# A change to a kernel

A Trainium2 kernel in Tile for eight cores. Each change is traced through the code before it is run; then its result is given, and at the end why.

## The inputs

From the reference program:

~~~python
kernel_name = 'mk_recurrent_d1_jaxref_r8_341a5f'
_drawn_inputs = setup_float32
def setup_float32(seed: int=0):
    np.random.seed(seed)
    _w = jnp.asarray
    def _L0_attn_setup():
        import jax, jax.numpy as jnp
        import numpy as np
        import math
        B, S, DM = (1, 256, 512)
        H, HKV, HD = (32, 8, 128)
        EPS = 1e-06
        NEG_INF = -1e+30
        def _alibi_slopes(n_heads: int) -> np.ndarray:
            start = 2 ** (-2 ** (-(math.log2(n_heads) - 3)))
            return np.array([start * start ** i for i in range(n_heads)], dtype=np.float32)
        def _rmsnorm(t, w):
            tf = t.astype(jnp.float32)
            inv = jax.lax.rsqrt(jnp.mean(tf * tf, axis=-1, keepdims=True) + EPS)
            return (tf * inv * w).astype(t.dtype)
        key = jax.random.key(0)
        ks = jax.random.split(key, 5)
        std = 0.02
        return {'x': jax.random.normal(ks[0], (B, S, DM), dtype=jnp.float32), 'Wq': jax.random.normal(ks[1], (H * HD, DM), dtype=jnp.float32) * std, 'Wk': jax.random.normal(ks[2], (HKV * HD, DM), dtype=jnp.float32) * std, 'Wv': jax.random.normal(ks[3], (HKV * HD, DM), dtype=jnp.float32) * std, 'Wo': jax.random.normal(ks[4], (H * HD, DM), dtype=jnp.float32).T * (std / math.sqrt(2 * 32)), 'q_norm_w': jnp.ones((HD,), dtype=jnp.float32), 'k_norm_w': jnp.ones((HD,), dtype=jnp.float32)}
    _L0_attn_in = _L0_attn_setup()
    def _L0_ffn_setup():
        import jax, jax.numpy as jnp
        import numpy as np
        B, S, H, I = (4, 256, 512, 1376)
        key = jax.random.key(0)
        k0, k1, k2, k3 = jax.random.split(key, 4)
        scale = 0.02
        return {'x': jax.random.normal(k0, (B, S, H), dtype=jnp.float32), 'w_gate': jax.random.normal(k1, (I, H), dtype=jnp.float32) * scale, 'w_up': jax.random.normal(k2, (I, H), dtype=jnp.float32) * scale, 'w_down': jax.random.normal(k3, (H, I), dtype=jnp.float32) * scale}
    _L0_ffn_in = _L0_ffn_setup()
    _d = {'L0_attn_x': _L0_attn_in['x'], 'L0_attn_Wq': _L0_attn_in['Wq'], 'L0_attn_Wk': _L0_attn_in['Wk'], 'L0_attn_Wv': _L0_attn_in['Wv'], 'L0_attn_Wo': _L0_attn_in['Wo'], 'L0_attn_q_norm_w': _L0_attn_in['q_norm_w'], 'L0_attn_k_norm_w': _L0_attn_in['k_norm_w'], 'L0_ffn_w_gate': _L0_ffn_in['w_gate'], 'L0_ffn_w_up': _L0_ffn_in['w_up'], 'L0_ffn_w_down': _L0_ffn_in['w_down']}
    _x0 = _d['L0_attn_x']
    _d['L0_attn_x'] = jax.random.normal(jax.random.fold_in(jax.random.key(0), 1), (2, 1024, 512), dtype=_x0.dtype)
    del _x0
    return _d
def setup_float32(seed=0):
    import zlib
    import numpy as np
    out = dict(_drawn_inputs(seed))
    spreads = {'L0_attn_q_norm_w': (1.0, 0.6), 'L0_attn_k_norm_w': (1.0, 0.6)}
    factors = {'L0_attn_Wq': 8.0,
     'L0_attn_Wk': 8.0,
     'L0_attn_Wv': 8.0,
     'L0_attn_Wo': 8.0,
     'L0_ffn_w_gate': 8.0,
     'L0_ffn_w_up': 8.0,
     'L0_ffn_w_down': 8.0}
    for name, (base, spread) in spreads.items():
        noise = np.random.default_rng([zlib.crc32(name.encode()), seed]).standard_normal(out[name].shape)
        drawn = base * np.exp(spread * noise) if base else spread * noise
        out[name] = jnp.asarray(drawn.astype(out[name].dtype))
    for name, factor in factors.items():
        out[name] = (out[name] * factor).astype(out[name].dtype)
    return out
def setup_inputs():
    return {k: jnp.asarray(v).astype(jnp.bfloat16) for k, v in setup_float32(0).items()}
~~~

## The kernel

This version passes the check below.

~~~python
import math
from contextlib import ExitStack
import numpy as np
import concourse.bass as bass
from concourse import mybir
from concourse.kernels.custom_comms.mesh import tile_mesh_allgather_device, tile_mesh_einops_device
F = mybir.ActivationFunctionType
A = mybir.AluOpType
X8 = ("core_a", "core_b", "hbm")
G8 = [list(range(8))]
SHIFT = 32.0
S, DM, H, HKV, HD, I = 1024, 512, 32, 8, 128, 1376
AC = [(0, 0, 4), (0, 4, 4), (1, 4, 4), (1, 0, 4)]
CH = [(0, 0, 0, 4, 0), (1, 0, 4, 4, 64), (2, 1, 4, 4, 0), (3, 1, 0, 2, 64), (3, 1, 2, 2, 96)]
def input_shard_spec():
    return {
        "L0_attn_Wq": (X8, None),
        "L0_attn_Wk": (X8, None),
        "L0_attn_Wv": (X8, None),
        "L0_attn_Wo": (None, X8),
    }
def _slopes():
    start = 2 ** (-(2 ** (-(math.log2(H) - 3))))
    s = np.array([start * start**i for i in range(H)], dtype=np.float32)
    return np.ascontiguousarray(s.reshape(8, 4)).astype(np.float32)
def kernel(tc, ins, outs):
    nc = tc.nc
    bf, f32, i32 = mybir.dt.bfloat16, mybir.dt.float32, mybir.dt.int32
    x, out = ins["L0_attn_x"], outs[0]
    pid = nc.gpsimd.partition_id()
    slopes_d = nc.inline_tensor(_slopes())
    with (
        tc.sbuf_pool(name="const", bufs=1) as cp,
        tc.sbuf_pool(name="work", bufs=2) as wp,
        tc.psum_pool(name="ps", bufs=2) as ps,
        tc.manual_schedule(engines={mybir.EngineType.SP, mybir.EngineType.Pool}),
        ExitStack() as early,
    ):
        xf = x.rearrange("b s d -> (b s) d")
        of = out.rearrange("b s d -> (b s) d")
        ep = early.enter_context(tc.sbuf_pool(name="early", bufs=1))
        wqkv = ep.tile([128, 4, 768], bf, name="wqkv")
        xT = [ep.tile([128, 4, 1024], bf, name=f"xT{b}") for b in range(2)]
        xt = ep.tile([128, 8, 512], bf, name="xt")
        xo = cp.tile([64, len(CH), 512], bf, name="xo")
        xo2 = cp.tile([128, 2, 512], bf, name="xo2")
        slo = cp.tile([128, 4], f32, name="slo")
        qkn = cp.tile([128, 2], bf, name="qkn")
        def load_xT(b, half):
            nc.sync.dma_start_transpose(out=xT[b][:, :, half * 512 : half * 512 + 512], in_=x[b][half * 512 : half * 512 + 512, :])
        nc.sync.dma_start_transpose(out=wqkv[:, :, 0:512], in_=ins["L0_attn_Wq"][:, :])
        nc.sync.dma_start_transpose(out=wqkv[:, :, 512:640], in_=ins["L0_attn_Wk"][:, :])
        nc.sync.dma_start_transpose(out=wqkv[:, :, 640:768], in_=ins["L0_attn_Wv"][:, :])
        load_xT(0, 0)
        xv = xf.rearrange("(t p) d -> p t d", p=128)
        nc.sync.dma_start(out=xt[:, 0:4], in_=xv[:, 0:4])
        load_xT(0, 1)
        nc.sync.dma_start(out=xt[:, 4:8], in_=xv[:, 4:8])
        load_xT(1, 0)
        nc.scalar.dma_start(out=qkn[:, 0:1], in_=ins["L0_attn_q_norm_w"].rearrange("(p o) -> p o", o=1))
        nc.scalar.dma_start(out=qkn[:, 1:2], in_=ins["L0_attn_k_norm_w"].rearrange("(p o) -> p o", o=1))
        slo1 = cp.tile([1, 4], f32, name="slo1")
        nc.gpsimd.dma_start(out=slo1[:], in_=slopes_d[bass.ds(pid, 1), :])
        cpl = cp.tile([128, 1], f32, name="cpl")
        nc.vector.memset(cpl[:], SHIFT)
        ones = cp.tile([128, 128], bf, name="ones")
        nc.vector.memset(ones[:], 1.0 / 512)
        u = ep.tile([128, 1024], f32, name="u")
        nc.gpsimd.iota(u[:], pattern=[[-1, 1024]], base=0, channel_multiplier=1, allow_small_or_imprecise_dtypes=True)
        nc.gpsimd.affine_select(out=u[:], in_=u[:], pattern=[[1, 1024]], compare_op=A.is_ge, fill=-1e30, base=0, channel_multiplier=-1)
        idn = cp.tile([128, 128], bf, name="idn")
        nc.gpsimd.memset(idn[:], 0.0)
        nc.gpsimd.affine_select(out=idn[:], in_=idn[:], pattern=[[-1, 128]], compare_op=A.not_equal, fill=1.0, base=0, channel_multiplier=1)
        vx = [cp.tile([128, 8, 129], bf, name=f"vx{b}") for b in range(2)]
        for b in range(2):
            nc.gpsimd.memset(vx[b][:, :, 128:129], 1.0)
        qkw = cp.tile([128, 1], f32, name="qkw")
        nc.vector.tensor_tensor(out=qkw[:], in0=qkn[:, 0:1], in1=qkn[:, 1:2], op=A.mult)
        onef = cp.tile([1, 128], f32, name="onef")
        nc.vector.memset(onef[:], 1.0)
        wc = ep.tile([128, 4, 768], bf, name="wc")
        wm = ep.tile([128, 768], bf, name="wm")
        psl = ps.tile([128, 4], f32, name="psl", tag="o")
        def means():
            nc.tensor.matmul(psl[:], lhsT=onef[:], rhs=slo1[:], start=True, stop=True)
            nc.vector.tensor_copy(slo[:], psl[:])
            for c0, c1 in ((0, 512), (512, 768)):
                pm = ps.tile([128, 512], f32, name="pm", tag="m")
                for k in range(4):
                    nc.tensor.matmul(pm[:, 0 : c1 - c0], lhsT=ones[:], rhs=wqkv[:, k, c0:c1], start=k == 0, stop=k == 3)
                nc.vector.tensor_copy(wm[:, c0:c1], pm[:, 0 : c1 - c0])
                for k in range(4):
                    nc.vector.tensor_tensor(out=wc[:, k, c0:c1], in0=wqkv[:, k, c0:c1], in1=wm[:, c0:c1], op=A.subtract)
        dec = cp.tile([128, 4, 1024], bf, name="dec")
        def decays():
            for h in range(4):
                nc.scalar.activation(dec[:, h, :], u[:], F.Exp, scale=slo[:, h : h + 1], bias=cpl[:])
        def rsqrt(dst, src, shp, nm):
            y = wp.tile(shp, f32, name=f"y{nm}", bufs=2)
            t = wp.tile(shp, f32, name=f"t{nm}", bufs=2)
            nc.vector.tensor_scalar(out=y[:].bitcast(i32), in0=src.bitcast(i32), scalar1=-0.5, scalar2=float(0x5F3759DF), op0=A.mult, op1=A.add)
            for it in range(3):
                o = dst if it == 2 else y[:]
                nc.vector.tensor_tensor(out=t[:], in0=y[:], in1=y[:], op=A.mult)
                nc.vector.scalar_tensor_tensor(out=t[:], in0=t[:], scalar=-0.5, in1=src, op0=A.mult, op1=A.mult)
                nc.vector.scalar_tensor_tensor(out=o, in0=t[:], scalar=1.5, in1=y[:], op0=A.add, op1=A.mult)
        mv = cp.tile([128, 16, 2], f32, name="mv")
        ve = cp.tile([128, 16], f32, name="ve")
        rv = cp.tile([128, 16], f32, name="rv")
        def sums(t0):
            st = wp.tile([128, 2, 6], f32, name="st")
            for i in range(2):
                nc.vector.bn_stats(out=st[:, i], in_=xt[:, (t0 + i) % 8, :])
            return st
        def variances(t0, st):
            for i in range(2):
                nc.vector.bn_aggr(out=mv[:, t0 + i], in_=st[:, i])
            nc.vector.tensor_scalar(out=ve[:, t0 : t0 + 2].unsqueeze(2), in0=mv[:, t0 : t0 + 2, 1:2], scalar1=1e-5, scalar2=None, op0=A.add)
        def rstd(t0):
            nc.scalar.sqrt(rv[:, t0 : t0 + 2], ve[:, t0 : t0 + 2])
            nc.vector.reciprocal(rv[:, t0 : t0 + 2], rv[:, t0 : t0 + 2])
        qkT = [cp.tile([128, 8, 5, 128], bf, name=f"qkT{b}") for b in range(2)]
        kT = [cp.tile([128, 1024], bf, name=f"kT{b}") for b in range(2)]
        def qkv_units(b, t0):
            st = {}
            T = b * 8 + t0
            def mm(i):
                def q():
                    if i == 0:
                        st["ssq"] = wp.tile([128, 2, 5], f32, name="ssq", bufs=3)
                        st["p2"] = ps.tile([128, 2, 256], f32, name="p2", tag="mo"[T // 2 % 2])
                    p1 = ps.tile([128, 512], f32, name="p1", tag="s", bufs=4)
                    st[i] = p1
                    for k in range(4):
                        nc.tensor.matmul(p1[:], lhsT=xT[b][:, k, (t0 + i) * 128 : (t0 + i + 1) * 128], rhs=wc[:, k, 0:512], start=k == 0, stop=k == 3)
                    squares(i, range(4))
                def kv():
                    for k in range(4):
                        nc.tensor.matmul(st["p2"][:, i, :], lhsT=xT[b][:, k, (t0 + i) * 128 : (t0 + i + 1) * 128], rhs=wc[:, k, 512:768], start=k == 0, stop=k == 3)
                    if i == 1:
                        squares(0, (4,))
                        squares(1, (4,))
                return [q, kv]
            def squares(i, js):
                for j in js:
                    junk = ep.tile([128, 128], bf, name="junk", bufs=2)
                    src = st[i][:, j * 128 : (j + 1) * 128] if j < 4 else st["p2"][:, i, 0:128]
                    nc.scalar.activation(junk[:], src, F.Square, accum_out=st["ssq"][:, i, j : j + 1])
            def vcopy():
                for i in range(2):
                    nc.scalar.mul(vx[b][:, t0 + i, 0:128], st["p2"][:, i, 128:256], rv[:, T + i : T + i + 1])
            def norm1():
                st["z"] = z = wp.tile([128, 2, 5], f32, name="z", bufs=2)
                nc.vector.scalar_tensor_tensor(out=z[:], in0=st["ssq"][:], scalar=1e6 / 128, in1=ve[:, T : T + 2].unsqueeze(2).to_broadcast([128, 2, 5]), op0=A.mult, op1=A.add)
            def norm2():
                z = st["z"]
                ri = wp.tile([128, 2, 5], f32, name="ri", bufs=2)
                nc.scalar.activation(z[:], z[:], F.Sqrt, scale=1e-6)
                nc.vector.reciprocal(ri[:], z[:])
                qk = ep.tile([128, 2, 5, 128], bf, name="qk", bufs=2)
                nc.vector.tensor_tensor(out=qk[:, :, 4], in0=st["p2"][:, :, 0:128], in1=ri[:, :, 4:5].to_broadcast([128, 2, 128]), op=A.mult)
                for i in range(2):
                    nc.vector.tensor_tensor(
                        out=qk[:, i, 0:4],
                        in0=st[i][:].rearrange("p (h d) -> p h d", h=4),
                        in1=ri[:, i, 0:4].unsqueeze(2).to_broadcast([128, 4, 128]),
                        op=A.mult,
                    )
                nc.sync.dma_start_transpose(out=qkT[b][:, t0 : t0 + 2].rearrange("p t h d -> p (t h) d"), in_=qk[:].rearrange("p t h d -> p (t h d)"))
                after_pair(b, t0)
            (qa, ka), (qb, kb) = mm(0), mm(1)
            return qa, qb, ka, kb, vcopy, norm1, norm2
        def scale_k(b, t0, n):
            nc.vector.tensor_scalar(out=kT[b][:, t0 * 128 : (t0 + n) * 128].rearrange("p (t d) -> p t d", t=n), in0=qkT[b][:, t0 : t0 + n, 4, :], scalar1=qkw[:], scalar2=None, op0=A.mult)
        wgT = cp.tile([128, 4, I], bf, name="wgT")
        wuT = cp.tile([128, 4, I], bf, name="wuT")
        wdT = cp.tile([128, 11, 512], bf, name="wdT")
        woT = cp.tile([128, 4, 512], bf, name="woT")
        HI = 688
        def tload(o, i):
            return lambda: nc.sync.dma_start_transpose(out=o, in_=i)
        gu = [
            tload(wT[:, :, r0 : r0 + HI], ins[nm][r0 : r0 + HI, :])
            for r0 in (0, HI)
            for wT, nm in ((wgT, "L0_ffn_w_gate"), (wuT, "L0_ffn_w_up"))
        ]
        wd = [tload(wdT[:, a : a + n, :], ins["L0_ffn_w_down"][:, c0 : c0 + n * 128]) for a, n, c0 in ((0, 5, 0), (5, 5, 640), (10, 1, I - 128))]
        loads = {
            (0, 0): [lambda: load_xT(1, 1)],
            (0, 2): [],
            (0, 4): gu[0:1],
            (0, 6): [tload(woT[:], ins["L0_attn_Wo"][:, :])],
            (1, 0): gu[1:2],
            (1, 2): gu[2:3],
            (1, 4): gu[3:4],
            (1, 6): wd,
        }
        def after_pair(b, t0):
            for f in loads[b, t0]:
                f()
        xnoT = [cp.tile([128, 4, 128], bf, name=f"xnoT{b}") for b in range(2)]
        inter = cp.tile([128, 11, 256], bf, name="inter")
        gT = cp.tile([128, 4, 256], f32, name="gT")
        def own_loads():
            for c, (_, b, qb0, nqb, co) in enumerate(CH):
                w = nqb * 16
                row = xf[bass.ds(pid * w + b * S + qb0 * 128, w), :]
                nc.gpsimd.dma_start(out=xo2[co : co + w, b, :], in_=row)
            for c, (_, b, qb0, nqb, co) in enumerate(CH):
                w = nqb * 16
                nc.gpsimd.dma_start(out=xo[0:w, c, :], in_=xf[bass.ds(pid * w + b * S + qb0 * 128, w), :])
        def own_ln(b):
            def f():
                st = wp.tile([128, 6], f32, name="st")
                m2 = wp.tile([128, 2], f32, name="m2")
                v1 = wp.tile([128, 1], f32, name="v1")
                r1 = wp.tile([128, 1], f32, name="r1")
                nc.vector.bn_stats(out=st[:], in_=xo2[:, b, :])
                nc.vector.bn_aggr(out=m2[:], in_=st[:])
                nc.vector.tensor_scalar(out=v1[:], in0=m2[:, 1:2], scalar1=1e-5, scalar2=None, op0=A.add)
                rsqrt(r1[:], v1[:], [128, 1], "o")
                xn = wp.tile([128, 512], bf, name="xn")
                nc.vector.tensor_scalar(out=xn[:], in0=xo2[:, b, :], scalar1=m2[:, 0:1], scalar2=r1[:], op0=A.subtract, op1=A.mult)
                pT = ps.tile([128, 4, 128], bf, name="m", tag="m")
                for k in range(4):
                    nc.tensor.transpose(pT[:, k, :], xn[:, k * 128 : (k + 1) * 128], idn[:])
                nc.vector.tensor_copy(xnoT[b][:], pT[:])
            return f
        def ffn_up(i):
            st = {}
            def half(w):
                def f():
                    c0 = i * 128 if i < 10 else I - 128
                    if w == 0:
                        st["p"] = ps.tile([128, 512], f32, name="m", tag="m")
                    pg = st["p"]
                    for b in range(2):
                        for k in range(4):
                            nc.tensor.matmul(pg[:, w * 256 + b * 128 : w * 256 + b * 128 + 128], lhsT=(wgT, wuT)[w][:, k, c0 : c0 + 128], rhs=xnoT[b][:, k, :], start=k == 0, stop=k == 3)
                    if w == 1:
                        th = wp.tile([128, 256], f32, name="th", bufs=2)
                        nc.scalar.activation(th[:], pg[:, 0:256], F.Tanh, scale=0.5)
                        t1 = wp.tile([128, 256], f32, name="t1", bufs=2)
                        nc.vector.scalar_tensor_tensor(out=t1[:], in0=th[:], scalar=1.0, in1=pg[:, 0:256], op0=A.add, op1=A.mult)
                        nc.vector.tensor_tensor(out=inter[:, i, :], in0=t1[:], in1=pg[:, 256:512], op=A.mult)
                return f
            return [half(0), half(1)]
        def ffn_down(d):
            st = {}
            def part(i0, i1):
                def f():
                    if i0 == 0:
                        st["p"] = ps.tile([128, 512], f32, name="m", tag="m")
                        if d == 0:
                            nc.vector.memset(wdT[0:32, 10, :], 0.0)
                    pg = st["p"]
                    for i in range(i0, i1):
                        nc.tensor.matmul(pg[:, 0:256], lhsT=wdT[:, i, d * 128 : (d + 1) * 128], rhs=inter[:, i, :], start=i == 0, stop=i == 10)
                    if i1 == 11:
                        th = wp.tile([128, 256], f32, name="th", bufs=2)
                        nc.scalar.activation(th[:], pg[:, 0:256], F.Tanh, scale=0.25)
                        nc.vector.scalar_tensor_tensor(out=gT[:, d, :], in0=th[:], scalar=1.0, in1=pg[:, 0:256], op0=A.add, op1=A.mult)
                return f
            return [part(0, 4), part(4, 8), part(8, 11)]
        rinv = cp.tile([128, 2, 4, 8], f32, name="rinv")
        SC = 1.0 / math.sqrt(HD)
        loc, ats, attnTs, parts, reds = {}, {}, {}, {}, {}
        def s_units(n):
            c, h = divmod(n, 4)
            b, q0, nqb = AC[c]
            segs = [(kb, max(q0, kb), (q0 + nqb - max(q0, kb)) * 128) for kb in range(q0 + nqb)]
            banks = []
            for sg in sorted(segs, key=lambda g: -g[2]):
                for bk in banks:
                    if sum(g[2] for g in bk) + sg[2] <= 512:
                        bk.append(sg)
                        break
                else:
                    banks.append([sg])
            def unit(bk):
                def f():
                    pt = ps.tile([128, 512], f32, name="pt", tag="s", bufs=4)
                    pr = wp.tile([128, 512], bf, name="pr", bufs=20)
                    off = 0
                    for kb, qs, wd in bk:
                        nc.tensor.matmul(pt[:, off : off + wd], lhsT=kT[b][:, kb * 128 : (kb + 1) * 128], rhs=qkT[b][:, qs : q0 + nqb, h, :], start=True, stop=True)
                        loc[n, kb] = (pr, off, qs)
                        off += wd
                    nc.scalar.activation(pr[:, 0:off], pt[:, 0:off], F.Exp, scale=SC)
                    off = 0
                    for kb, qs, wd in bk:
                        c0 = (qs - kb) * 128
                        nc.vector.tensor_tensor(out=pr[:, off : off + wd], in0=pr[:, off : off + wd], in1=dec[:, h, c0 : c0 + wd], op=A.mult)
                        off += wd
                return f
            return [unit(bk) for bk in banks]
        def pv_units(n):
            c, h = divmod(n, 4)
            b, q0, nqb = AC[c]
            st = {}
            def unit(half, j, k0, k1):
                def f():
                    qb = q0 + half * 2 + j
                    if n not in ats:
                        ats[n] = wp.tile([128, nqb, 128], bf, name=f"at{nqb}", tag="at", bufs=3)
                    if j == 0 and k0 == 0:
                        st["po"] = ps.tile([128, 2, 129], f32, name="o", tag="o")
                    po = st["po"]
                    for kb in range(k0, k1):
                        pr, off, qs = loc[n, kb]
                        o = off + (qb - qs) * 128
                        nc.tensor.matmul(po[:, j, :], lhsT=pr[:, o : o + 128], rhs=vx[b][:, kb, :], start=kb == 0, stop=kb == qb)
                    if j == 1 and k1 == qb + 1:
                        ri = rinv[:, b, h, q0 + half * 2 : q0 + half * 2 + 2]
                        nc.vector.reciprocal(ri.unsqueeze(2), po[:, :, 128:129])
                        nc.vector.tensor_tensor(out=ats[n][:, half * 2 : half * 2 + 2, :], in0=po[:, :, 0:128], in1=ri.unsqueeze(2).to_broadcast([128, 2, 128]), op=A.mult)
                return f
            us = []
            for half in range(nqb // 2):
                for j in range(2):
                    nk = q0 + half * 2 + j + 1
                    cuts = [0, nk] if nk <= 4 else [0, nk // 2, nk]
                    us += [unit(half, j, a, e) for a, e in zip(cuts, cuts[1:])]
            return us
        def t_unit(n):
            def f():
                c, h = divmod(n, 4)
                nqb = AC[c][2]
                if h == 0:
                    attnTs[c] = wp.tile([128, 4, nqb * 128], bf, name=f"attnT{nqb}", tag="attnT", bufs=3)
                pT = ps.tile([128, nqb * 128], bf, name="m", tag="m")
                for j in range(nqb):
                    nc.tensor.transpose(pT[:, j * 128 : (j + 1) * 128], ats[n][:, j, :], idn[:])
                nc.vector.tensor_copy(attnTs[c][:, h, :], pT[:])
            return f
        def oproj(c):
            ac, b, q0, nqb, co = CH[c]
            w, nt = nqb * 16, nqb * 128
            o = (q0 - AC[ac][1]) * 128
            def unit(d):
                def f():
                    if d == 0:
                        parts[c] = wp.tile([128, 8, 4, w], bf, name=f"part{nqb}", tag="part", bufs=3)
                    pp = ps.tile([128, nt], f32, name="m", tag="m")
                    for h in range(4):
                        nc.tensor.matmul(pp[:], lhsT=woT[:, h, d * 128 : (d + 1) * 128], rhs=attnTs[ac][:, h, o : o + nt], start=h == 0, stop=h == 3)
                    nc.scalar.copy(parts[c][:, :, d, :], pp[:].rearrange("p (s t) -> p s t", s=8))
                return f
            return [unit(d) for d in range(4)]
        def scatter(c):
            def f():
                nqb = CH[c][3]
                reds[c] = wp.tile([128, 4 * nqb * 16], bf, name=f"red{nqb}", tag="red", bufs=5)
                tile_mesh_einops_device(tc, reds[c][:], parts[c][:].rearrange("p s d t -> p s (d t)"), reduce="R P S F -> S P F", replica_groups=G8, op=A.add, stream=f"rs{c % 2}")
            return f
        def final(c):
            def f():
                _, b, q0, nqb, co = CH[c]
                w, nt = nqb * 16, nqb * 128
                prod = wp.tile([128, 4, w], bf, name=f"prod{nqb}", tag="prod", bufs=2)
                nc.vector.scalar_tensor_tensor(out=prod[:], in0=reds[c][:].rearrange("p (d t) -> p d t", d=4), scalar=0.25, in1=gT[:, :, b * 128 + co : b * 128 + co + w], op0=A.mult, op1=A.mult)
                pT = ps.tile([w, 512], bf, name="m", tag="m")
                for d in range(4):
                    nc.tensor.transpose(pT[:, d * 128 : (d + 1) * 128], prod[:, d, :], idn[:])
                fo = wp.tile([w, 512], bf, name=f"fo{nqb}", tag="fo", bufs=2)
                nc.vector.tensor_tensor(out=fo[:], in0=pT[:], in1=xo[0:w, c, :], op=A.add)
                every = lp.tile([w, 8, 512], bf, name=f"every{c}")
                tile_mesh_allgather_device(tc, every[:], fo[:], "R p f -> S p R f", replica_groups=G8, stream=f"ag{c % 2}")
                row = b * S + q0 * 128
                nc.sync.dma_start(out=of[row : row + nt, :].rearrange("(r p) f -> p r f", r=8), in_=every[:])
            return f
        def merge(*streams):
            tagged = []
            for si, s in enumerate(streams):
                for i, f in enumerate(s):
                    tagged.append(((i + 0.5) / len(s), si, i, f))
            for *_, f in sorted(tagged, key=lambda g: g[:3]):
                f()
        def run(fs):
            for f in fs:
                f()
        own_loads()
        with tc.manual_schedule(engines={mybir.EngineType.Activation, mybir.EngineType.DVE}):
            means()
            decays()
            variances(0, sums(0))
            variances(2, sums(2))
            nc.sync.dma_start(out=xt[:, 0:4], in_=xv[:, 8:12])
            prev = None
            for i, (b, t0) in enumerate((b, t0) for b in range(2) for t0 in range(0, 8, 2)):
                qa, qb, ka, kb, vcopy, norm1, norm2 = qkv_units(b, t0)
                if prev:
                    prev()
                qa()
                qb()
                rstd(i * 2)
                ka()
                kb()
                vcopy()
                if i < 6:
                    st = sums(i * 2 + 4)
                norm1()
                if i < 6:
                    variances(i * 2 + 4, st)
                if i == 1:
                    nc.sync.dma_start(out=xt[:, 4:8], in_=xv[:, 12:16])
                if i == 4:
                    scale_k(0, 0, 4)
                if i == 6:
                    scale_k(0, 4, 4)
                prev = norm2
            prev()
        for t0 in (0, 4):
            scale_k(1, t0, 4)
        early.close()
        lp = early.enter_context(tc.sbuf_pool(name="late", bufs=1))
        up = [ffn_up(i) for i in range(11)]
        dn = [ffn_down(d) for d in range(4)]
        fill = {
            0: [own_ln(0), own_ln(1)],
            1: up[0] + up[1],
            2: up[2] + up[3],
            3: up[4],
            4: up[5] + up[6],
            5: up[7],
            6: up[8],
            7: up[9] + up[10],
            8: dn[0] + dn[1],
            9: oproj(0) + [scatter(0)],
            10: dn[2],
            11: dn[3],
            12: oproj(1) + [scatter(1)],
            13: oproj(2)[:2] + [final(0)],
            14: oproj(2)[2:] + [scatter(2)],
            15: [final(1)],
        }
        N = 4 * len(AC)
        run(s_units(0))
        for n in range(N):
            pv = pv_units(n)
            if n:
                pv.insert(1, t_unit(n - 1))
            merge(s_units(n + 1) if n + 1 < N else [], pv, fill.get(n, []))
        t_unit(N - 1)()
        for c in (3, 4):
            run(oproj(c))
            scatter(c)()
        for c in (2, 3, 4):
            final(c)()
~~~

## The check

Each version is built for the chip and then run in the instruction-level simulator with its race detector on. The run must end, and the outputs must be finite and agree with the reference within bounds. A version can fail by a data race, a semaphore race, a deadlock, NaN or inf, wrong values, a read of memory that it has not written, or a refusal by the build. The simulator fills memory that was never written with NaN and refuses most reads of bytes that still belong to an earlier tile. Tile gives a tile its slot at its first write; tiles of one tag take their slots in the order in which the code first writes them, while other ready work may be reordered; a deadlock over slots is found when the kernel is built.

## Change 1, to the kernel above

~~~diff
--- before.py
+++ after.py
@@ -107,10 +107,12 @@
         mv = cp.tile([128, 16, 2], f32, name="mv")
         ve = cp.tile([128, 16], f32, name="ve")
         rv = cp.tile([128, 16], f32, name="rv")
-        def sums(t0):
+        def sums(t0, between=None):
             st = wp.tile([128, 2, 6], f32, name="st")
             for i in range(2):
                 nc.vector.bn_stats(out=st[:, i], in_=xt[:, (t0 + i) % 8, :])
+                if between and i == 0:
+                    between()
             return st
         def variances(t0, st):
             for i in range(2):
@@ -353,21 +355,24 @@
                 reds[c] = wp.tile([128, 4 * nqb * 16], bf, name=f"red{nqb}", tag="red", bufs=5)
                 tile_mesh_einops_device(tc, reds[c][:], parts[c][:].rearrange("p s d t -> p s (d t)"), reduce="R P S F -> S P F", replica_groups=G8, op=A.add, stream=f"rs{c % 2}")
             return f
-        def final(c):
+        def final(*cs):
             def f():
-                _, b, q0, nqb, co = CH[c]
-                w, nt = nqb * 16, nqb * 128
-                prod = wp.tile([128, 4, w], bf, name=f"prod{nqb}", tag="prod", bufs=2)
-                nc.vector.scalar_tensor_tensor(out=prod[:], in0=reds[c][:].rearrange("p (d t) -> p d t", d=4), scalar=0.25, in1=gT[:, :, b * 128 + co : b * 128 + co + w], op0=A.mult, op1=A.mult)
-                pT = ps.tile([w, 512], bf, name="m", tag="m")
-                for d in range(4):
-                    nc.tensor.transpose(pT[:, d * 128 : (d + 1) * 128], prod[:, d, :], idn[:])
-                fo = wp.tile([w, 512], bf, name=f"fo{nqb}", tag="fo", bufs=2)
-                nc.vector.tensor_tensor(out=fo[:], in0=pT[:], in1=xo[0:w, c, :], op=A.add)
-                every = lp.tile([w, 8, 512], bf, name=f"every{c}")
-                tile_mesh_allgather_device(tc, every[:], fo[:], "R p f -> S p R f", replica_groups=G8, stream=f"ag{c % 2}")
-                row = b * S + q0 * 128
-                nc.sync.dma_start(out=of[row : row + nt, :].rearrange("(r p) f -> p r f", r=8), in_=every[:])
+                w = CH[cs[0]][3] * 16
+                fo = wp.tile([w, len(cs), 512], bf, name=f"fo{len(cs)}_{w}", bufs=2)
+                for i, c in enumerate(cs):
+                    _, b, q0, nqb, co = CH[c]
+                    prod = wp.tile([128, 4, w], bf, name=f"prod{nqb}", tag="prod", bufs=2)
+                    nc.vector.scalar_tensor_tensor(out=prod[:], in0=reds[c][:].rearrange("p (d t) -> p d t", d=4), scalar=0.25, in1=gT[:, :, b * 128 + co : b * 128 + co + w], op0=A.mult, op1=A.mult)
+                    pT = ps.tile([w, 512], bf, name="m", tag="m")
+                    for d in range(4):
+                        nc.tensor.transpose(pT[:, d * 128 : (d + 1) * 128], prod[:, d, :], idn[:])
+                    nc.vector.tensor_tensor(out=fo[:, i], in0=pT[:], in1=xo[0:w, c, :], op=A.add)
+                every = lp.tile([w, 8, len(cs), 512], bf, name=f"every{cs[0]}")
+                tile_mesh_allgather_device(tc, every[:].rearrange("p r c f -> p r (c f)"), fo[:].rearrange("p c f -> p (c f)"), "R p f -> S p R f", replica_groups=G8, stream=f"ag{cs[0] % 2}")
+                for i, c in enumerate(cs):
+                    _, b, q0, nqb, co = CH[c]
+                    row = b * S + q0 * 128
+                    nc.sync.dma_start(out=of[row : row + nqb * 128, :].rearrange("(r p) f -> p r f", r=8), in_=every[:, :, i])
             return f
         def merge(*streams):
             tagged = []
@@ -398,10 +403,9 @@
                 kb()
                 vcopy()
                 if i < 6:
-                    st = sums(i * 2 + 4)
-                norm1()
-                if i < 6:
-                    variances(i * 2 + 4, st)
+                    variances(i * 2 + 4, sums(i * 2 + 4, norm1))
+                else:
+                    norm1()
                 if i == 1:
                     nc.sync.dma_start(out=xt[:, 4:8], in_=xv[:, 12:16])
                 if i == 4:
@@ -417,22 +421,20 @@
         up = [ffn_up(i) for i in range(11)]
         dn = [ffn_down(d) for d in range(4)]
         fill = {
-            0: [own_ln(0), own_ln(1)],
-            1: up[0] + up[1],
-            2: up[2] + up[3],
-            3: up[4],
-            4: up[5] + up[6],
-            5: up[7],
-            6: up[8],
-            7: up[9] + up[10],
-            8: dn[0] + dn[1],
-            9: oproj(0) + [scatter(0)],
-            10: dn[2],
+            1: [own_ln(0), own_ln(1)],
+            2: up[0] + up[1],
+            3: up[2] + up[3],
+            4: up[4] + up[5],
+            5: up[6] + up[7],
+            6: oproj(0),
+            7: [scatter(0)] + up[8] + up[9],
+            8: up[10] + dn[0],
+            9: oproj(1) + [scatter(1)],
+            10: dn[1] + dn[2],
             11: dn[3],
-            12: oproj(1) + [scatter(1)],
-            13: oproj(2)[:2] + [final(0)],
-            14: oproj(2)[2:] + [scatter(2)],
-            15: [final(1)],
+            12: oproj(2) + [scatter(2)],
+            13: [final(0, 1)],
+            15: [final(2)],
         }
         N = 4 * len(AC)
         run(s_units(0))
@@ -445,5 +447,5 @@
         for c in (3, 4):
             run(oproj(c))
             scatter(c)()
-        for c in (2, 3, 4):
+        for c in (3, 4):
             final(c)()
~~~

### Trace

1. Hunks in order.
   - `sums` gains `between`, called after the first `bn_stats`. It touches the `st` tile and the DVE order.
   - `final(*cs)` joins several chunks: `fo` becomes `[w, len(cs), 512]` under new names, `every` becomes `[w, 8, len(cs), 512]`, there is one all-gather, and the output DMA runs per chunk.
   - The qkv loop passes `norm1` into `sums`.
   - The `fill` table is rearranged: own_ln, up, dn, oproj, scatter and final move.
   - The tail runs `final` for chunks 3 and 4 only.

2. `sums(i * 2 + 4, norm1)`. Does `norm1` read something that is not yet there?
   - It reads `st["ssq"]`, filled by the Square activations in `qa`, `qb` and `kb`, all issued earlier in the trip. It also reads `ve[:, T : T + 2]`.
   - Trip i=0: T=0, written by `variances(0, sums(0))` before the loop. Trip i=3: T=6, written by trip 1's `variances(6, ...)`. Trip i=7: T=14, written in trip 5, and the `else` branch calls `norm1()`.
   - `norm1` writes only `z`. The inner `st` in `sums` is a local tile, and the closure's `st` in `qkv_units` is a separate dict.
   - `xt` reuse: the trip i=1 reload of `xt[:, 4:8]` still follows `sums(6)`. This hunk closes.

3. Shapes in `final(0, 1)`.
   - `w = 64`; both chunks have nqb=4, so w agrees.
   - `fo[:, i]` is `[64, 512]`, the same as `pT[:]` and `xo[0:64, c, :]`. The add has one PSUM input and one SBUF input, legal on VectorE, and the output is in SBUF.
   - The gather source is `[64, 1024]` and the destination `[64, 8, 1024]`. Both rearranges merge adjacent dims and dim 0 stays the partition.
   - The output DMA reads `every[:, :, i]`, `[64, 8, 512]`, against `(r p) f -> p r f` with 8 × 64 = 512 rows. This agrees.
   - `final(2)`: w=64. `final(3)` and `final(4)`: w=32. `nqb` is set in the inner loop before `prod` is named.
   - Streams: cs[0] = 0, 2, 3, 4 gives ag0, ag0, ag1, ag0. The inside of the gather is not printed.

4. Space, since `fo` may now take three tags: 2 × 2048 + 2 × 1024 + 2 × 1024 = 8192 bytes against 2048. Per partition, with 32-byte rounding:
   - const: xo 5120, xo2 2048, five small tiles 160, ones and idn 512, vx 4160, onef 512, dec 8192, mv/ve/rv 256, qkT 20480, kT 4096, wgT and wuT 22016, wdT 11264, woT 4096, xnoT 2048, inter 5632, gT 4096, rinv 256. The sum is 94944.
   - work: small tiles 896, xn/th/t1 6144, pr 20480, at 3072, attnT 12288, part 12288, red 2560, prod 1024, fo 8192. The sum is 66944.
   - early: wqkv 6144, xT 16384, xt 8192, u 4096, wc 6144, wm 1536, junk 512, qk 5120. The sum is 48128.
   - The total is 210016. The Trainium skill's SBUF page gives about 208 KiB usable, so about 2,800 bytes are spare.
   - late: every0 16384 + three × 8192 = 40960, below early's 48128. The printed tiles fit; any SBUF taken inside the communication helpers is not shown.

5. `fill` slots 0 to 5. Slot 0 is now missing, and `fill.get(0, [])` gives an empty list whose inner loop never divides. `own_ln` at 1 precedes `up[0]` at 2, so `xnoT` is written before the gate matmuls. `up` runs 0..7 in slots 2..5, 8 and 9 in slot 7, and 10 in slot 8.

6. `dn`. Slot 8 is `up[10] + dn[0]`, one stream in list order, so `inter[:, 10]` is written before `dn[0]` part (8, 11). The memset of `wdT[0:32, 10, :]` stays in `dn[0]`'s first part. `dn[1]` and `dn[2]` are in 10 and `dn[3]` in 11, so all of `gT` is written before slot 13's `final(0, 1)`.

7. `oproj` reads `attnTs[ac][:, h, ...]` for h 0..3. Is each head transposed first? Head 4·ac+3 is transposed by `t_unit(n - 1)` in iteration n = 4·ac+4.
   - `oproj(0)`, ac=0: needs `t_unit(3)`, issued in n=4. It now stands at 6, so this closes.
   - `oproj(1)`, ac=1: needs `t_unit(7)`, issued in n=8. It stands at 9, so this closes.
   - `oproj(2)`, ac=2: needs `t_unit(11)`, issued in n=12. It stands at 12, the same iteration, so `merge` decides.

8. `merge` at n=12, by hand. The key is `(i + 0.5) / len(s)`, then the stream number.
   - Stream 0, `s_units(13)`: q0=0, nqb=4; widths 512, 384, 256, 128 pack into banks [512], [384, 128], [256]. Three units, keys 0.167, 0.5, 0.833.
   - Stream 1, `pv_units(12)`: nk = 1, 2, 3, 4, each with one cut, so four units. With `pv.insert(1, t_unit(n - 1))` there are five, keys 0.1, 0.3, 0.5, 0.7, 0.9. `t_unit(11)` has 0.3.
   - Stream 2, `oproj(2) + [scatter(2)]`: five, keys 0.1, 0.3, 0.5, 0.7, 0.9.
   - Order: pv unit 0 (0.1, 1), oproj(2) d=0 (0.1, 2), s unit 0 (0.167), `t_unit(11)` (0.3, 1), oproj(2) d=1 (0.3, 2), and so on.
   So oproj(2) d=0 is traced before `t_unit(11)`.

9. What that d=0 unit reads: `rhs=attnTs[ac][:, h, o : o + nt]` with ac=2, o=0, nt=512, h = 0, 1, 2, 3. Heads 0 to 2 were written by `t_unit(8)`, `t_unit(9)` and `t_unit(10)` in n = 9, 10, 11. Head 3, `attnTs[2][:, 3, :]`, is written only by `nc.vector.tensor_copy(attnTs[c][:, h, :], pT[:])` in `t_unit(11)`, later in program order. Could dependency tracking repair the order? Dependencies follow the traced accesses, so the later copy becomes a write after this read, and the matmul does not wait for it.

10. What lies in those bytes. `attnT` has bufs=3, and attnTs[2] is the third tile of the tag. In a fresh slot, head 3's 1024 bytes per partition were never written. If the slot is one that attnTs[0] gave back after `oproj(0)` in n=6, they still belong to that earlier tile. Either way the read at h=3 is refused or takes NaN.

11. Does the old table have the same read? It had `oproj(1)` at 12 and `oproj(2)[:2]` at 13, one iteration after `t_unit(11)`. The fault is new.

12. Remaining places. `final(0, 1)` at 13 follows scatter(1) at 9, and `final(2)` at 15 follows scatter(2) at 12. `red` has 5 slots for 5 tiles. The tail's oproj(3) and oproj(4) follow `t_unit(15)`. `part` has 3 slots for 5 chunks, used in the same order as before. No second fault appears.

13. Weighing. The early read of `attnTs[2][:, 3, :]` is certain on every schedule, since program order itself places it before the only write. Space is tight but closes on the printed tiles. NaN in the output would be a consequence of the same read, met later. The forecast is a failure by a read of memory not yet written.

Verdict before the run: it reads memory that it has not written, or goes out of bounds (chance of passing: 3 in 100).

### Result

The version read memory that it had not written, or went out of bounds.

~~~text
concourse.bass_interp.WorkerFailure: Worker process crashed during simulation: 1 (exit code 1), 2 (exit code 1), 3 (exit code 1), 4 (exit code 1), 5 (exit code 1), 6 (exit code 1), 7 (exit code 1), 8 (exit code 1)
Worker 1 raised RuntimeError: Attempt to read data for sbuf tensor attnT4_1645 (id: 269) accessed memory that's uninitialized
(The other workers' errors are in this exception's `raised`, and on stderr.)
~~~

## Trying a fix

Steps 7 to 10 found it: `attnT4_1645` is an `attnT4` tile, and `oproj(2)` in slot 12 reads head 3 of `attnTs[2]` before `t_unit(11)`. The repair must place every `oproj(2)` unit after n=12; slot 13 does, keeping joined gathers. `oproj(0)` and `oproj(1)` are safe.

~~~diff
--- before.py
+++ after.py
@@ -433,6 +433,5 @@
             10: dn[1] + dn[2],
             11: dn[3],
-            12: oproj(2) + [scatter(2)],
-            13: [final(0, 1)],
+            13: oproj(2) + [scatter(2), final(0, 1)],
             15: [final(2)],
         }
~~~

In n=13 all four heads of `attnTs[2]` are already written, so no `oproj(2)` unit meets an unwritten byte. One stream keeps list order: `scatter(2)` still precedes `final(0, 1)`, and `final(2)` stays at 15. No tile or slot count changes, and the failing build already reached simulation, so space fitted. The remaining risk is a race hidden behind the crash, in the wider gather or in two successive uses of `ag0`; this is unlikely. Chance of passing: 86 in 100.

The patched version passed the check.

The pass confirms that the order in slot 12 was the fault; the patched version was not run on a chip. The patch cures it and gives up the overlap of `oproj(2)` with n=12. "must place every `oproj(2)` unit after n=12" is false: only `t_unit(11)` has to come first. `pv.insert(0, t_unit(n - 1))` would give it key 0.1 in the lower stream, by the code; this is untested.

## Why change 1 failed

Dependencies follow the traced accesses, so a write traced after a read waits for that read and cannot feed it; `merge` fixes the traced order by `(i + 0.5) / len(s)`, then by stream. Before the change the old table held the chunk's projection back to slot 13, a whole iteration behind its last transpose. On a chip (not run) the matmuls would take whatever bytes lie in head 3, giving wrong values.

The trace in hindsight. Steps 7 to 10 decided it, and their reading holds. Recounted: the merge keys, the three `s_units(13)` banks, the space sums (94944, 66944, 48128, total 210016) and the `norm1` trips all hold. The build finished, which settles step 4's doubt about unprinted SBUF use in the helpers. Step 3's unprinted gather is covered by the patched version's pass, in the simulator. Step 10 left open whether the bytes were fresh or another tile's; the message says uninitialized. Step 12's finding of no second fault agrees with the pass.

To carry over. When a work unit moves to another slot of an interleaving schedule and so comes to share an iteration with its producer or its consumer, compute the merge keys of its producer and of its first consumer within the same iteration; sharing the iteration does not put the producer first.
